# A change to a kernel

A Trainium2 kernel in raw Bass for eight cores. Each change is traced through the code before it is run; then its result is given, and at the end why.

## The inputs

From the reference program:

~~~python
kernel_name = 'mk_recurrent_d1_jaxref_1024_852f9b'
~~~

The reference program's inputs, by name, type and shape, before any split over the cores:

~~~text
L0_attn_x: float32 [8, 4096, 1024]
L0_attn_ln_gamma: float32 [1024]
L0_attn_ln_beta: float32 [1024]
L0_attn_in_proj_w: float32 [1024, 4096]
L0_attn_conv_w: float32 [2048, 1, 4]
L0_attn_conv_b: float32 [2048]
L0_attn_x_proj_w: float32 [2048, 32]
L0_attn_dt_proj_w: float32 [2048, 2048]
L0_attn_dt_proj_b: float32 [2048]
L0_attn_A_log: float32 [2048, 16]
L0_attn_D_param: float32 [2048]
L0_attn_out_proj_w: float32 [2048, 1024]
L0_ffn_weight: float32 [1024, 1024]
L0_ffn_aux_weight1: float32 [1024, 1024]
L0_ffn_aux_weight2: float32 [1024, 1024]
L0_ffn_bias: float32 [1024]
~~~

## The kernel

This version passes the check below. Parts that the changes do not touch are left out, as marked.

~~~python
import numpy as np
import ml_dtypes
from contextlib import ExitStack
import concourse.bass as bass
import concourse.mybir as mybir
from concourse.bass_utils import run_bass_kernel_spmd
F32 = mybir.dt.float32
BF16 = mybir.dt.bfloat16
AF = mybir.ActivationFunctionType
ALU = mybir.AluOpType
D, DI, S, T = 1024, 2048, 16, 4096
NJ, NK = DI // 128, D // 128
TS = 1024
HT = TS // 2
NCH = T // TS
NQ = NCH * NJ
NT = T // 128
TT = TS // 128
EPS = 1e-5
CLAMP = 20.0
P_CB, P_DTB, P_GAM, P_BET, P_D = 0, 16, 32, 40, 48
C_EPS, C_EPS2, C_ONE, C_CL = 0, 1, 2, 3
NW = 2 * NK * 128
LNJ = (0, 1, 3, 4, 9, 10, 12, 14)
LNT = tuple(j + 1 for j in LNJ)
LATE = ((0,) * 9 + (3, 1) + (0,) * 5,
        (0, 0, 3, 3, 1, 3, 3, 1, 0, 3, 1, 3, 3, 1, 3, 0))
MJ = (1, 2, 3, 4)
OJ = tuple(range(5, 16))
NO = len(OJ)
def items(j):
    if j < 7:
        return [j]
    if j == 7:
        return [7, 8]
    return [j + 1] if j < 15 else []
class Slot:
    def __init__(self, q):
        c, j = divmod(q, NJ)
        self.c, self.j, self.q = c, j, q
        front = c < NCH - 1
        self.its = [(c + 1) * NJ + i for i in items(j)] if front else []
        self.ln = c < NCH - 2 and j in LNJ
        self.lt = c < NCH - 2 and j in LNT
        self.n = (c + 2) * TT + LNJ.index(j) if self.ln else None
        self.nt = (c + 2) * TT + LNT.index(j) if self.lt else None
        two = len(self.its) == 2
        spill = front and j == 8
        last = front and j == NJ - 1
        b = LATE[c < NCH - 2][j] if front else 0
        self.p_d = 4 if last else 3 if spill else b - 1
        self.a_d = (self.p_d + 4, self.p_d + 6)
        k = self.p_d + 7
        self.a_sp = (k, k + 1, k + 2)
        self.v_mx = max(11, k + 3) if front else 11
        if last:
            self.p_t, self.a_xh, self.a_xn = 10, (13, 14), 15
        else:
            self.p_t, self.a_xh, self.a_xn = 4 + b, (9 + b // 2, 10 + b // 2), \
                11 + b // 2
        if self.lt:
            self.p_u, self.p_v, self.a_u = 9 + b // 2, 11 + b // 2, 12 + b // 2
            self.a_v, self.p_z, self.a_z = 15, 16, 19
        elif spill:
            self.p_u, self.p_v, self.a_u = 10, 12, 14
            self.a_v, self.p_z, self.a_z = 15, 16, 19
        elif two:
            self.p_u, self.p_v, self.a_u, self.a_v = 13, 16, 16, 20
            self.p_z = self.a_z = None
        else:
            self.p_u, self.p_v, self.a_u = 3 + b, 6 + b, 7 + b
            self.a_v = self.p_z = max(11, 10 + b)
            self.a_z = self.a_v + 4
        self.two, self.spill, self.last = two, spill, last
def z_of(q):
    s = Slot(q)
    if s.c == NCH - 1 or s.j == 0:
        return None
    if s.last:
        return (s.c + 2) * NJ - 1
    return s.its[0] - 1
def bank_order():
    for n in range(TT):
        yield "T", n
    for i in range(NJ):
        yield "u", i
        yield "z", i
        yield "v", i
        if i % 2 == 0 and i:
            yield "T", TT + i // 2 - 1
    yield "x", 0
    yield "d", 0
    yield "T", 2 * TT - 1
    for q in range(NQ):
        c, j = divmod(q, NJ)
        if c < NCH - 1 and j == NJ - 1:
            yield "x", c + 1
        if q + 1 < NQ:
            yield "d", q + 1
        if c < NCH - 2 and j in LNT:
            yield "T", (c + 2) * TT + LNT.index(j)
        if c < NCH - 1:
            its = [(c + 1) * NJ + i for i in items(j)]
            if j == 8:
                yield "z", its[0] - 1
            for i in its:
                yield "u", i
                yield "v", i
                if len(its) < 2 or i == its[0]:
                    yield "z", i
        elif j in MJ:
            for m in range(4):
                yield "m", 4 * (j - 1) + m
        elif j in OJ:
            yield "f", OJ.index(j)
            yield "s", OJ.index(j)
def bank_set(kind, n):
    if kind == "u" and n < NJ:
        return 0
    if kind == "z" and n < NJ or kind == "T" and n < 2 * TT:
        return 1
    return 2 if kind == "x" and n == 0 else 3
def number_groups():
    made, grp = [0] * 4, {}
    for key in bank_order():
        grp[key] = made[bank_set(*key)]
        made[bank_set(*key)] += 1
    return grp
GRP = number_groups()
def build_program():
    nc = bass.Bass("TRN2", target_bir_lowering=False,
                   dynamic_dma_scratch_size=1024)
    def din(name, shape, dt=F32):
        return nc.dram_tensor(name, list(shape), dt, kind="ExternalInput").ap()
    x_tm = din("x_tm", [T, D])
    win_t = din("win_t", [NJ, 128, NW])
    wdt_t = din("wdt_t", [NJ, 128, DI])
    wz_t = din("wz_t", [40, 128, D])
    xpw_t = din("xpw_t", [128, NJ * S])
    cw_t = din("cw_t", [128, 4 * NJ])
    alog_t = din("alog_t", [128, NJ * S])
    prm_t = din("prm_t", [128, 64])
    fb_t = din("fb_t", [3, D])
    msk_t = din("msk_t", [3, 3])
    idb_t = din("idb_t", [128, 128], BF16)
    out_tm = nc.dram_tensor("out_tm", [T, D], F32, kind="ExternalOutput").ap()
    def scr(name, shape, dt=BF16):
        return nc.dram_tensor(name, list(shape), dt, kind="Internal").ap()
    win_sp = scr("win_sp", [NJ, 128, NW])
# ... lines 150 to 152 left out
    fb_sp = scr("fb_sp", [3, D])
    xn_sp = scr("xn_sp", [128, NT, D])
    xh_sp = scr("xh_sp", [128, NCH, TT * D])
    sz_sp = scr("sz_sp", [128, NJ, T])
    b_sp = scr("b_sp", [NCH, S, TS])
    yb_sp = scr("yb_sp", [128, NT, NJ, 128])
    with ExitStack() as stack:
        e = stack.enter_context
        def sb(name, shape, dt=BF16):
            return e(nc.sbuf_tensor(name, list(shape), dt))
# ... lines 163 to 204 left out
        psf = e(nc.psum_tensor("psf", [128, 4096], F32))
        blk = e(nc.Block())
        def prmv(i):
            return prm[:, i:i + 1]
        def cl(i):
            return cells[:, i:i + 1]
        dab = [psf[:, i * TS:(i + 1) * TS] for i in range(2)]
        yps = psf[:, 2 * TS:3 * TS]
        def bank(p, kind, n):
            b = 2 * bank_set(kind, n) + p
            return psf[:, b * HT:(b + 1) * HT]
        def b_sem(sm, p, kind, n):
            return sm[2 * bank_set(kind, n) + p]
        x0 = brep.rearrange("p s t -> p (s t)").bitcast(F32).rearrange(
            "p (n d) -> p n d", n=TT)
# ... lines 220 to 241 left out
        xnt = brep[:, 8:12].rearrange("p s t -> p (s t)").rearrange(
            "p (n k t) -> p n k t", n=4, k=NK)
        def sem(name):
            return e(nc.semaphore(name))
        def sems(name, n=2):
            return [sem(f"{name}{i}") for i in range(n)]
        c_ld = sem("c_ld")
        v_c, g_c, a_c = sem("v_c"), sem("g_c"), sem("a_c")
        p_b, e_b = sems("p_b", 8), sems("e_b", 8)
        d_x0, d_x = sems("d_x0", TT), sems("d_x")
        v_st, a_lr, a_rr, v_nm, a_mu, a_mr, a_nm = (sem(n) for n in (
            "v_st", "a_lr", "a_rr", "v_nm", "a_mu", "a_mr", "a_nm"))
        v_bs, v_c2, g_s = sem("v_bs"), sem("v_c2"), sem("g_s")
        d_xns, d_xhs, d_xh = sems("d_xns"), sem("d_xhs"), sem("d_xh")
        d_wi, v_cw = sems("d_wi", 3), sem("v_cw")
        d_wis, d_win = sems("d_wis"), sems("d_win")
        d_wds, d_wdt = sem("d_wds"), sem("d_wdt")
        g_cd, d_cds, d_cd = sem("g_cd"), sem("d_cds"), sem("d_cd")
        d_wst, a_wz, d_wzs = sem("d_wst"), sem("a_wz"), sem("d_wzs")
        d_fbs, d_fb = sem("d_fbs"), sem("d_fb")
        a_hi, a_ho = sem("a_hi"), sem("a_ho")
        d_szs, d_sz = sems("d_szs"), sem("d_sz")
        d_bst, d_br = sems("d_bst"), sems("d_br", 4)
        a_n0 = sem("a_n0")
        a_rl, a_ex, a_ln = sem("a_rl"), sem("a_ex"), sem("a_ln")
        v_dl, a_zs = sem("v_dl"), sem("a_zs")
        g_w, g_b, a_da, v_h, a_hs = (sem(n) for n in (
            "g_w", "g_b", "a_da", "v_h", "a_hs"))
        p_y, p_ud, v_yb, d_yb = (sem(n) for n in (
            "p_y", "p_ud", "v_yb", "d_yb"))
        d_w3, d_wt, d_wo = sem("d_w3"), sems("d_wt"), sem("d_wo")
        d_ybt, d_xnt, d_xo = sems("d_ybt", 4), sems("d_xnt", 4), sems("d_xo", 4)
        d_out = sems("d_out", 4)
        d_xno, d_ybs, d_xos, d_outs = (sem(n) for n in (
            "d_xno", "d_ybs", "d_xos", "d_outs"))
        a_sis, v_ts, g_xs = sem("a_sis"), sem("v_ts"), sem("g_xs")
        p_f, a_th, a_si, p_s, v_t, g_x = (sem(n) for n in (
            "p_f", "a_th", "a_si", "p_s", "v_t", "g_x"))
        def filled(h, i, kind, n):
            h.wait_ge(b_sem(p_b, i, kind, n), GRP[kind, n] + 1)
        def read_out(h, i, kind, n):
            h.wait_ge(b_sem(e_b, i, kind, n), GRP[kind, n] + 1)
        def lnf_of(n):
            return n % 2 if n < TT else 1
        def pieces(q):
            return [p for p in (2 * (q - 28), 2 * (q - 28) + 1) if 0 <= p < 40]
        @blk.sync
        def _(h):
            for t, src in ((prm, prm_t), (cw, cw_t), (idb, idb_t),
                           (msk, msk_t), (fbx[0:3, 0:D], fb_t),
                           (wst[:, 0:NJ * S], xpw_t)):
                h.dma_start(out=t[:] if src is not fb_t else t,
                            in_=src).then_inc(c_ld, 16)
            h.dma_start(out=aneg.rearrange("p j s -> p (j s)"),
                        in_=alog_t).then_inc(c_ld, 16)
            def load_w(i):
                h.dma_start(out=wsg[i % 3], in_=win_t[i] if i < NJ else
                            wdt_t[i - NJ]).then_inc(d_wi[i % 3], 16)
            def load_x(n):
                if n >= 2 * TT + 2:
                    h.wait_ge(a_nm, n - 2 * TT - 1)
                elif n >= TT + 2:
                    h.wait_ge(v_nm, n - 1)
                h.dma_start(out=xb[:, n % 2, :], in_=x_tm[
                    n * 128:(n + 1) * 128, :]).then_inc(d_x[n % 2], 16)
            def store_ln(n):
                read_out(h, 1, "T", n)
                h.dma_start(out=xn_sp[:, n, :], in_=lnf[:, lnf_of(n)].rearrange(
                    "p k t -> p (k t)")).then_inc(d_xns[lnf_of(n)], 16)
                if n >= TT:
                    read_out(h, 0, "T", n)
                    c, t = divmod(n, TT)
                    h.dma_start(out=xh_sp[:, c, t * D:(t + 1) * D],
                                in_=lnf[:, 0].rearrange(
                                    "p k t -> p (k t)")).then_inc(d_xhs, 16)
            def load_xh(c):
                h.wait_ge(d_xhs, 16 * TT * c)
                filled(h, 1, "z", c * NJ - 1)
                h.dma_start(out=xh.rearrange("p a k t -> p (a k t)"),
                            in_=xh_sp[:, c, :]).then_inc(d_xh, 16)
            def store_sz(i):
                c, j = divmod(i, NJ)
                if i >= NJ:
                    h.wait_ge(a_zs, i - NJ + 1)
                for p in range(2):
                    if i < NJ:
                        read_out(h, p, "z", i)
                    h.dma_start(out=sz_sp[:, j, c * TS + p * HT:
                                          c * TS + (p + 1) * HT],
                                in_=szo[:, p, :]).then_inc(d_szs[p], 16)
            def load_sz(q):
                c, j = divmod(q, NJ)
                for p in range(2):
                    h.wait_ge(d_szs[p], 16 * (q + 1))
                if q:
                    h.wait_ge(v_yb, q)
                h.dma_start(out=szr[:], in_=sz_sp[
                    :, j, c * TS:(c + 1) * TS]).then_inc(d_sz, 16)
            def store_b(c):
                for p in range(2):
                    read_out(h, p, "x", c)
                    h.dma_start(out=b_sp[c, :, p * HT:(p + 1) * HT],
                                in_=bsb[:, p, :]).then_inc(d_bst[p], 16)
                for p in range(2):
                    h.wait_ge(d_bst[p], 16 * (c + 1))
            def load_b(c, g):
                if c:
                    h.wait_ge(g_b, 8 * (NJ * c - 1) + 2 * (g + 1))
                h.dma_start(
                    out=brep[:, 4 * g:4 * g + 4, :].rearrange(
                        "p s t -> p (s t)"),
                    in_=b_sp[c, 4 * g:4 * g + 4, :].rearrange(
                        "(o s) t -> o (s t)", o=1).broadcast_to(
                            [128, 4 * TS])).then_inc(d_br[g], 16)
            def load_item(i):
                filled(h, 1, "z", i - 2)
                h.wait_ge(d_wis[i % 2], 16 * 8)
                h.dma_start(out=win[:, i % 2].rearrange(
                    "p a k m -> p (a k m)"),
                    in_=win_sp[i % NJ]).then_inc(d_win[i % 2], 16)
            def load_cd(i):
                h.wait_ge(d_cds, 16 * 4)
                if i > NJ:
                    filled(h, 1, "v", i - 1)
                h.dma_start(out=cdg.rearrange("p i c -> p (i c)"),
                            in_=cd_sp[:, i % NJ, :]).then_inc(d_cd, 16)
            def store_y(q):
                c, j = divmod(q, NJ)
                h.wait_ge(v_yb, q + 1)
                h.dma_start(out=yb_sp[:, c * TT:(c + 1) * TT, j, :],
                            in_=yb.rearrange("p (n t) -> p n t", n=TT)
                            ).then_inc(d_yb, 16)
# ... lines 374 to 402 left out
            nst = 0
            def stage(src):
                nonlocal nst
                if nst:
                    h.wait_ge(a_wz, nst)
                else:
                    h.wait_ge(v_c, 1)
                h.dma_start(out=wst[:], in_=src).then_inc(d_wst, 16)
                nst += 1
            stage(wdt_t[1][:, 0:D])
            load_cd(NJ)
            store_sz(NJ - 1)
            h.wait_ge(v_cw, NJ + 1)
            h.dma_start(out=wdt_sp[0], in_=wdt.rearrange(
                "p k m -> p (k m)")).then_inc(d_wds, 16)
            store_b(0)
            for g in range(4):
                load_b(0, g)
            load_sz(0)
            stage(wdt_t[1][:, D:2 * D])
            store_ln(2 * TT - 1)
            load_xh(1)
            load_item(NJ)
            def load_os(o):
                if o == 0:
                    filled(h, 1, "m", 2 * NK - 1)
                    h.wait_ge(d_yb, 16 * (NCH - 1) * NJ)
                    for p in range(2):
                        h.wait_ge(d_szs[p], 16 * NQ)
                    h.wait_ge(a_wz, 30 + 40)
                if o >= 2:
                    filled(h, 1, "s", o - 2)
                h.dma_start(out=xns[o % 2].rearrange("p k t -> p (k t)"),
                            in_=xn_sp[:, o, :]).then_inc(d_xno, 16)
                h.dma_start(out=ybs[:, o % 2].rearrange("p j t -> p (j t)"),
                            in_=yb_sp[:, o].rearrange("p j t -> p (j t)")
                            ).then_inc(d_ybs, 16)
            def load_xos(o):
                if o:
                    h.wait_ge(d_outs, 16 * o)
                h.dma_start(out=xos[:], in_=x_tm[
                    o * 128:(o + 1) * 128, :]).then_inc(d_xos, 16)
            def store_os(o):
                h.wait_ge(g_xs, o + 1)
                h.dma_start(out=out_tm[o * 128:(o + 1) * 128, :],
                            in_=xos[:]).then_inc(d_outs, 16)
                if o + 1 < NO:
                    load_xos(o + 1)
            def store_wdt(t):
                h.wait_ge(a_wz, 2 * t)
                h.dma_start(out=wdt_sp[t], in_=wdt.rearrange(
                    "p k m -> p (k m)")).then_inc(d_wds, 16)
            def store_wz(p):
                h.wait_ge(a_wz, 30 + p + 1)
                h.dma_start(out=wz_sp[p], in_=wcb[:]).then_inc(d_wzs, 16)
            store_wdt(1)
            xnx = 2 * TT
            load_x(xnx)
            xnx += 1
            for q in range(NQ):
                s = Slot(q)
                c, j = s.c, s.j
                if q + 2 < NJ:
                    stage(wdt_t[q + 2][:, 0:D])
                if pieces(q):
                    stage(wz_t[pieces(q)[0]])
                if s.two:
                    load_item(s.its[1])
                if s.spill:
                    load_cd(s.its[0])
# ... lines 473 to 506 left out
                if s.its and s.its[-1] % NJ != NJ - 1:
                    load_item(s.its[-1] + 1)
                if c < NCH - 2 and j == NJ - 1:
                    load_xh(c + 2)
                    load_item((c + 2) * NJ)
                    load_cd((c + 2) * NJ)
                if q + 2 < NJ:
                    store_wdt(q + 2)
                if c == NCH - 1:
                    if j == 0:
                        h.wait_ge(d_wzs, 16 * 40)
                        h.wait_ge(d_xhs, 16 * (NT - TT))
                        h.wait_ge(d_xns[0], 16 * TT // 2)
                        h.wait_ge(d_xns[1], 16 * (NT - TT // 2))
                        for k in range(NK):
                            h.dma_start(out=w3[:, k, :],
                                        in_=wz_sp[k]).then_inc(d_w3, 16)
                        filled(h, 1, "v", NQ - 1)
                        filled(h, 1, "z", NQ - 1)
                        h.wait_ge(d_fbs, 16)
                        h.dma_start(out=fb3, in_=fb_sp).then_inc(d_fb, 16)
                        for m in range(2):
                            h.dma_start(out=win[:, m, 0].rearrange(
                                "p k m -> p (k m)"),
                                in_=wz_sp[NK + m]).then_inc(d_wt[m], 16)
                        h.wait_ge(p_ud, (NCH - 1) * NJ)
                        for k in range(NJ):
                            h.dma_start(out=wout[:, k, :],
                                        in_=wz_sp[24 + k]).then_inc(d_wo, 16)
                    if j in MJ:
                        for m in range(4 * (j - 1), 4 * j):
                            if m + 2 < 2 * NK:
                                filled(h, 1, "m", m)
                                h.dma_start(out=win[:, m % 2, 0].rearrange(
                                    "p k m -> p (k m)"),
                                    in_=wz_sp[NK + m + 2]).then_inc(
                                        d_wt[m % 2], 16)
                    if j in OJ:
                        load_os(OJ.index(j))
                        if j == OJ[0]:
                            load_xos(0)
                    if j - 1 in OJ:
                        store_os(OJ.index(j - 1))
            store_y(NQ - 1)
            store_os(NO - 1)
            def load_o(o):
                t = NO + o
                if o == 0:
                    h.wait_ge(g_b, 8 * NQ)
                if o >= 4:
                    h.wait_ge(p_f, 2 * (o - 3))
                    h.wait_ge(p_s, 2 * (o - 3))
                h.dma_start(out=xnt[:, o % 4].rearrange("p k t -> p (k t)"),
                            in_=xn_sp[:, t, :]).then_inc(d_xnt[o % 4], 16)
                if o == 0:
                    h.wait_ge(d_yb, 16 * (NQ - 1))
                if t == (NCH - 1) * TT:
                    h.wait_ge(d_yb, 16 * NQ)
                h.dma_start(out=ybt[:, o % 4].rearrange("p j t -> p (j t)"),
                            in_=yb_sp[:, t].rearrange("p j t -> p (j t)")
                            ).then_inc(d_ybt[o % 4], 16)
                if o == 0:
                    h.wait_ge(p_ud, NQ)
                if o >= 4:
                    h.wait_ge(d_out[o % 4], 16 * (o // 4))
                h.dma_start(out=xo[:, o % 4, :], in_=x_tm[
                    t * 128:(t + 1) * 128, :]).then_inc(d_xo[o % 4], 16)
            for o in range(2):
                load_o(o)
            for o in range(NT - NO):
                if o + 2 < NT - NO:
                    load_o(o + 2)
                h.wait_ge(g_x, o + 1)
                t = NO + o
                h.dma_start(out=out_tm[t * 128:(t + 1) * 128, :],
                            in_=xo[:, o % 4, :]).then_inc(d_out[o % 4], 16)
            for p in range(4):
                h.wait_ge(d_out[p], 16 * ((NT - NO - p + 3) // 4))
            h.wait_ge(d_outs, 16 * NO)
        @blk.vector
        def _(h):
# ... lines 588 to 596 left out
            def stats(n, src):
                for p in range(2):
                    i = h.bn_stats(bst[:, n % 2, p, :],
                                   src[:, p * HT:(p + 1) * HT])
                i.then_inc(v_bs, 1)
                h.wait_ge(v_bs, n + 1)
                h.bn_aggr(st[:, n, :], bst[:, n % 2].rearrange(
                    "p a b -> p (a b)")).then_inc(v_st, 1)
            def norm(n, src):
                h.wait_ge(a_rr, n + 1)
                h.wait_ge(v_st, n + 1)
                for p in range(2):
                    if n:
                        filled(h, p, "T", n - 1)
                    i = h.tensor_scalar(
                        ln_tm[:, p, :], src, st[:, n, 0:1],
                        rr[:, n, 1 - p:2 - p], ALU.subtract, ALU.mult)
                i.then_inc(v_nm, 1)
# ... lines 615 to 626 left out
            def cast(i):
                h.wait_ge(d_wi[i % 3], 16 * (i // 3 + 1))
                if i < NJ:
                    if i >= 2:
                        filled(h, 1, "z", i - 2)
                        h.wait_ge(d_wis[i % 2], 16 * (i // 2))
                    dst = win[:, i % 2].rearrange("p a k m -> p (a k m)")
                else:
                    dst = wdt.rearrange("p k m -> p (k m)")
                h.tensor_copy(dst, wsg[i % 3]).then_inc(v_cw, 1)
# ... lines 637 to 645 left out
                def bias_step(i):
                    nonlocal nb
                    i.then_inc(v_c2, 1)
                    nb += 1
                    h.wait_ge(v_c2, nb)
# ... lines 651 to 674 left out
            def delta(d):
                h.wait_ge(a_ln, d + 1)
                h.tensor_tensor(dl[:, d % 2, :], dl[:, d % 2, :], sp[:],
                                ALU.max).then_inc(v_dl, 1)
            def gate(q):
                h.wait_ge(p_ud, q + 1)
                h.wait_ge(p_y, S * (q + 1))
                h.wait_ge(d_sz, 16 * (q + 1))
                if q:
                    h.wait_ge(d_yb, 16 * q)
                h.tensor_tensor(yb[:], yps, szr[:], ALU.mult).then_inc(v_yb, 1)
            def product(o, p):
                filled(h, p, "s", o)
                h.wait_ge(a_sis, o + 1)
                g = gts[:, p * HT:(p + 1) * HT]
                h.tensor_tensor(g, bank(p, "s", o), g, ALU.mult).then_inc(
                    b_sem(e_b, p, "s", o), 1)
            delta(0)
            tile_xh(2 * TT - 1)
            for q in range(NQ):
                sl = Slot(q)
                c, j, n = sl.c, sl.j, sl.n
                for s in range(S):
                    m = q * S + s
                    h.wait_ge(a_da, m + 1)
                    if s % 2 == 0:
                        h.wait_ge(g_b, m // 2 + 1)
                    if m >= 8:
                        h.wait_ge(p_y, m - 7)
                        if m % 4 == 0 and m // 4 - 2 < (NCH - 1) * NJ * 4:
                            h.wait_ge(a_hs, m // 4 - 1)
                    if c and s % 4 == 0:
                        h.wait_ge(a_hs, 4 * (q - NJ) + s // 4 + 1)
                    h.tensor_tensor_scan(
                        hb[:, m % 8, :], dab[m % 2], pbf[
                            :, m // 2 % 3, s % 2, :],
                        0.0 if c == 0 else hst[:, j, s:s + 1],
                        ALU.mult, ALU.add).then_inc(v_h, 1)
                    if s == 1 and q:
                        gate(q - 1)
                    if s == 1 and sl.ln:
                        h.wait_ge(d_x[n % 2], 16 * ((n - TT) // 2 + 1))
                        stats(n, xb[:, n % 2, :])
                    if q + 1 < NQ and s == sl.v_mx:
                        delta(q + 1)
                    if c == NCH - 1 and j in OJ and s in (14, 15):
                        product(OJ.index(j), s - 14)
            gate(NQ - 1)
            for o in range(NT - NO):
                h.wait_ge(a_si, o + 1)
                for p in range(2):
                    b = 4 + 2 * (o % 2) + p
                    g = gt[:, o % 2, p * HT:(p + 1) * HT]
                    h.wait_ge(p_s, 2 * o + p + 1)
                    h.tensor_tensor(g, psf[:, b * HT:(b + 1) * HT], g,
                                    ALU.mult).then_inc(v_t, 1)
        @blk.scalar
        def _(h):
            h.wait_ge(c_ld, 16 * 7)
            an = aneg.rearrange("p j s -> p (j s)")
            h.activation(an, an, AF.Exp).then_inc(a_c, 1)
            h.wait_ge(v_c, 1)
            def roots(n):
                h.wait_ge(v_st, n + 1)
                h.activation(lr[:, n, 0:1], st[:, n, 1:2], AF.Ln,
                             bias=cl(C_EPS))
                h.activation(lr[:, n, 1:2], st[:, n, 1:2], AF.Ln,
                             bias=cl(C_EPS2), scale=1.0 + EPS).then_inc(
                                 a_lr, 1)
                h.wait_ge(a_lr, n + 1)
                h.activation(rr[:, n, :], lr[:, n, :], AF.Exp,
                             scale=-0.5).then_inc(a_rr, 1)
            def tile_xh(n, k0=0, k1=NK):
                if k0 == 0:
                    filled(h, 0, "T", n)
                if n < TT:
                    dst = xh[:, n]
                else:
                    dst = lnf[:, 0]
                    if k0 == 0:
# ... lines 755 to 762 left out
            def mean_r(n, k):
                if k == 0:
                    h.wait_ge(a_rr, n + 1)
                    h.activation(nmr[:, n, :], rr[:, n, :], AF.Identity,
                                 scale=st[:, n, 0:1]).then_inc(a_mu, 1)
                else:
                    h.wait_ge(a_mu, n - 2 * TT + 1)
                    h.activation(nmr[:, n, :], nmr[:, n, :], AF.Identity,
                                 scale=-1.0).then_inc(a_mr, 1)
            def norm(n, p):
                h.wait_ge(a_mr, n - 2 * TT + 1)
                filled(h, p, "T", n - 1)
                h.activation(ln_tm[:, p, :], xb[:, n % 2, :], AF.Identity,
                             bias=nmr[:, n, 1 - p:2 - p],
                             scale=rr[:, n, 1 - p:2 - p]).then_inc(
                                 a_nm if p else a_n0, 1)
            def tile_xn(n):
                filled(h, 1, "T", n)
                if n >= TT:
                    h.wait_ge(d_xns[1], 16 * (n - TT // 2))
                elif n >= 2:
                    h.wait_ge(d_xns[n % 2], 16 * (n // 2))
                h.activation(lnf[:, lnf_of(n)].rearrange("p k t -> p (k t)"),
                             bank(1, "T", n).bitcast(BF16), AF.Copy).then_inc(b_sem(e_b, 1, "T", n), 1)
# ... lines 787 to 805 left out
            def z_out(i):
                for p in range(2):
                    filled(h, p, "z", i)
                    if i:
                        h.wait_ge(d_szs[p], 16 * i)
                    h.activation(szo[:, p, :], bank(p, "z", i), AF.Silu).then_inc(
                        b_sem(e_b, p, "z", i), 1)
            def z_raw(i, p):
                filled(h, p, "z", i)
                if i > NJ:
                    h.wait_ge(a_zs, i - NJ)
                h.activation(zf[:, p, :], bank(p, "z", i),
                             AF.Identity).then_inc(b_sem(e_b, p, "z", i), 1)
            def z_silu(i):
                for p in range(2):
                    read_out(h, p, "z", i)
                    h.wait_ge(d_szs[p], 16 * i)
                h.activation(szo.rearrange("p a t -> p (a t)"),
                             zf.rearrange("p a t -> p (a t)"),
                             AF.Silu).then_inc(a_zs, 1)
# ... lines 826 to 835 left out
            def b_out(c, p):
                filled(h, p, "x", c)
                if c:
                    h.wait_ge(d_bst[p], 16 * c)
                h.activation(bsb[:, p, :], bank(p, "x", c)[0:S, :],
                             AF.Copy).then_inc(b_sem(e_b, p, "x", c), 1)
# ... lines 842 to 905 left out
            def keep(g):
                q, k = divmod(g, 4)
                h.wait_ge(v_h, 4 * g + 4)
                h.activation(hst[:, q % NJ, 4 * k:4 * k + 4],
                             hb[:, 4 * (g % 2):4 * (g % 2) + 4, TS - 1],
                             AF.Copy).then_inc(a_hs, 1)
            def conv_wdt(t, k):
                if k == 0:
                    filled(h, 1, "d", t - 1)
                    h.wait_ge(d_wds, 16 * t)
                h.wait_ge(d_wst, 16 * (2 * t - 1 + k))
                h.activation(wdt[:, 8 * k:8 * k + 8, :].rearrange(
                    "p k m -> p (k m)"), wst[:], AF.Copy).then_inc(a_wz, 1)
            def ffn_w_out(m):
                dst = vv if m < NK else mm
                for p in range(2):
                    filled(h, p, "m", m)
                    h.activation(dst[:, m % NK, p * HT:(p + 1) * HT],
                                 bank(p, "m", m), AF.Copy).then_inc(b_sem(e_b, p, "m", m), 1)
            def conv_wz(p):
                h.wait_ge(d_wst, 16 * (30 + p + 1))
                if p:
                    h.wait_ge(d_wzs, 16 * p)
                h.activation(wcb[:], wst[:], AF.Copy).then_inc(a_wz, 1)
            def ffn_out(o):
                if o:
                    h.wait_ge(g_xs, o)
                for p in range(2):
                    filled(h, p, "f", o)
                    h.activation(gts[:, p * HT:(p + 1) * HT],
                                 bank(p, "f", o), AF.Tanh).then_inc(
                                     b_sem(e_b, p, "f", o), 1)
                for p in range(2):
                    read_out(h, p, "f", o)
                h.activation(gts, gts, AF.Silu).then_inc(a_sis, 1)
            conv_wdt(1, 0)
            sl = None
            for q in range(NQ):
                pv, sl = sl, Slot(q)
                c, j, n, nt, its = sl.c, sl.j, sl.n, sl.nt, sl.its
                for s in range(S):
                    m = q * S + s
                    decay(q, s)
                    if m >= 5 and m % 4 == 1 and m // 4 - 1 < (
                            NCH - 1) * NJ * 4:
                        keep(m // 4 - 1)
                    if q == 0 and s == 2:
# ... lines 953 to 970 left out
                    if sl.lt and s in sl.a_xh:
                        k = sl.a_xh.index(s)
                        tile_xh(nt, 4 * k, 4 * k + 4)
                    if sl.lt and s == sl.a_xn:
# ... lines 975 to 977 left out
                    if q + 1 < NQ:
                        if s in sl.a_d:
                            dt_out(q + 1, sl.a_d.index(s))
                        if s in sl.a_sp:
                            sp_step(q + 1, sl.a_sp.index(s))
                    if sl.two:
                        i = its[0]
                        if s in (8, 9):
                            u_out(i, s - 8)
                        if s == 10:
                            v_out(i)
                            z_silu(i - 1)
                        if s in (14, 15):
                            z_raw(i, s - 14)
                    elif sl.spill and s in (11, 12):
                        z_raw(its[0] - 1, s - 11)
                    if its and s in (sl.a_u, sl.a_u + 1):
                        u_out(its[-1], s - sl.a_u)
                    if its and s == sl.a_v:
                        v_out(its[-1])
                        if z_of(q) is not None:
                            z_silu(z_of(q))
                    if its and not sl.two and s in (sl.a_z, sl.a_z + 1):
                        z_raw(its[-1], s - sl.a_z)
                    if sl.last and s == 7:
                        z_silu(z_of(q))
                    if q + 2 < NJ and s in (12, 15):
                        conv_wdt(q + 2, (s - 12) // 3)
                    if pieces(q) and s in (4, 14):
                        conv_wz(pieces(q)[(s - 4) // 10])
                    if c == NCH - 1 and j - 1 in MJ and s == 1:
                        ffn_w_out(4 * (j - 1) - 1)
                    if c == NCH - 1 and j in MJ and s in (8, 11, 14):
                        ffn_w_out(4 * (j - 1) + (s - 8) // 3)
                    if c == NCH - 1 and j in OJ and s == 11:
                        ffn_out(OJ.index(j))
            for o in range(NT - NO):
                if o >= 2:
                    h.wait_ge(g_x, o - 1)
                if o == 0:
                    h.wait_ge(p_ud, NQ)
                for p in range(2):
                    h.wait_ge(p_f, 2 * o + p + 1)
                    b = 2 * (o % 2) + p
                    h.activation(gt[:, o % 2, p * HT:(p + 1) * HT],
                                 psf[:, b * HT:(b + 1) * HT],
                                 AF.Tanh).then_inc(a_th, 1)
                h.wait_ge(a_th, 2 * (o + 1))
                h.activation(gt[:, o % 2, :], gt[:, o % 2, :],
                             AF.Silu).then_inc(a_si, 1)
        @blk.tensor
        def _(h):
            def fill(p, kind, n):
                if GRP[kind, n]:
                    h.wait_ge(b_sem(e_b, p, kind, n), GRP[kind, n])
            def tile_t(n):
                if n < 2 * TT:
                    h.wait_ge(v_nm, n + 1)
                else:
                    h.wait_ge(a_n0, n - 2 * TT + 1)
                    h.wait_ge(a_nm, n - 2 * TT + 1)
                for p in range(2):
                    fill(p, "T", n)
                    for k in range(NK):
                        i = h.transpose(bank(p, "T", n).bitcast(BF16)[:, k * 128:(k + 1) * 128],
                                        ln_tm[:, p, k * 128:(k + 1) * 128],
                                        idb[:])
                    i.then_inc(b_sem(p_b, p, "T", n), 1)
            def in_proj(kind, i, p):
                if p == 0 and kind == "u":
                    if i < NJ:
                        h.wait_ge(v_cw, i + 1)
                    else:
                        h.wait_ge(d_win[i % 2], 16 * (i // 2 - NJ // 2 + 1))
                        h.wait_ge(d_xh, 16 * (i // NJ))
                fill(p, kind, i)
                for k in range(NK):
                    x = h.matmul(bank(p, kind, i).rearrange("p (a t) -> p a t", a=4),
                                 win[:, i % 2, 0 if kind == "u" else 1, k, :],
                                 xh[:, 4 * p:4 * p + 4, k, :],
                                 start=(k == 0), stop=(k == NK - 1))
                x.then_inc(b_sem(p_b, p, kind, i), 1)
# ... lines 1060 to 1075 left out
            def x_proj(c, p):
                read_out(h, p, "v", c * NJ + NJ - 1)
                fill(p, "x", c)
                for k in range(NJ):
                    x = h.matmul(bank(p, "x", c)[0:S, :], xp3[:, k, :],
                                 uc[:, c % 2, k, p * HT:(p + 1) * HT],
                                 start=(k == 0), stop=(k == NJ - 1))
                x.then_inc(b_sem(p_b, p, "x", c), 1)
            def x_part(k):
                for p in range(2):
                    read_out(h, p, "v", k)
                    x = h.matmul(bank(p, "x", 0)[0:S, :], xp3[:, k, :],
                                 uc[:, 0, k, p * HT:(p + 1) * HT],
                                 start=(k == 0), stop=(k == NJ - 1))
                    if k == NJ - 1:
                        x.then_inc(b_sem(p_b, p, "x", 0), 1)
# ... lines 1092 to 1115 left out
                        x.then_inc(p_ud, 1)
                x.then_inc(p_y, 1)
            def y_first(q):
                c, j = divmod(q, NJ)
                if q:
                    h.wait_ge(v_yb, q)
                else:
                    for p in range(2):
                        read_out(h, p, "x", 0)
                for p in range(2):
                    h.matmul(yps[:, p * HT:(p + 1) * HT], ddg[:, j, :],
                             uc[:, c % 2, j, p * HT:(p + 1) * HT],
                             start=True, stop=False)
            def ffn_w(m):
                h.wait_ge(d_wt[m % 2], 16 * (m // 2 + 1))
                if m == 0:
                    h.wait_ge(d_w3, 16 * NK)
                for p in range(2):
                    if m == NK:
                        read_out(h, 0, "m", NK - 1)
                        read_out(h, 1, "m", NK - 1)
                    fill(p, "m", m)
                    for k in range(NK):
                        x = h.matmul(bank(p, "m", m), win[:, m % 2, 0, k, :],
                                     (w3 if m < NK else vv)[
                                         :, k, p * HT:(p + 1) * HT],
                                     start=(k == 0), stop=(k == NK - 1))
                    x.then_inc(b_sem(p_b, p, "m", m), 1)
            def ffn_tile(o):
                if o == 0:
                    h.wait_ge(d_fb, 16)
                    for p in range(2):
                        read_out(h, p, "m", 2 * NK - 1)
                h.wait_ge(d_xno, 16 * (o + 1))
                for p in range(2):
                    fill(p, "f", o)
                    for k in range(NK):
                        h.matmul(bank(p, "f", o), xns[o % 2][:, k, :],
                                 mm[:, k, p * HT:(p + 1) * HT],
                                 start=(k == 0), stop=False)
                    h.matmul(bank(p, "f", o), one3[:],
                             fb3[:, p * HT:(p + 1) * HT], start=False,
                             stop=True).then_inc(b_sem(p_b, p, "f", o), 1)
            def out_tile(o):
                if o == 0:
                    h.wait_ge(d_wo, 16 * NJ)
                h.wait_ge(d_ybs, 16 * (o + 1))
                for p in range(2):
                    fill(p, "s", o)
                    for k in range(NJ):
                        h.matmul(bank(p, "s", o), ybs[:, o % 2, k, :],
                                 wout[:, k, p * HT:(p + 1) * HT],
                                 start=(k == 0), stop=False)
                    for k in range(4):
                        x = h.matmul(
                            bank(p, "s", o)[:, k * 128:(k + 1) * 128],
                            xns[o % 2][:, 4 * p + k, :], idb[:], start=False,
                            stop=(k == 3))
                    x.then_inc(b_sem(p_b, p, "s", o), 1)
            h.wait_ge(c_ld, 16 * 7)
            h.wait_ge(v_c, 1)
            for n in range(TT):
                tile_t(n)
            for p in range(2):
                read_out(h, p, "T", TT - 1)
            for i in range(NJ):
                for kind in ("u", "z"):
                    for p in range(2):
                        in_proj(kind, i, p)
                for p in range(2):
                    conv(i, p)
                if i:
                    x_part(i - 1)
                if i % 2 == 0 and i:
                    tile_t(TT + i // 2 - 1)
            x_part(NJ - 1)
            for p in range(2):
                dt_proj(0, p)
            tile_t(2 * TT - 1)
            h.wait_ge(g_c, 1)
            sl = None
            for q in range(NQ):
# ... lines 1198 to 1202 left out
                y_first(q)
                for s in range(S):
                    y_sum(q, s)
                    if pv and pv.two and s + 16 in (pv.p_v, pv.p_v + 1):
                        conv(pv.its[1], s + 16 - pv.p_v)
                    if sl.last and s in (1, 2):
                        x_proj(c + 1, s - 1)
                    if q + 1 < NQ and sl.p_d >= 0 and s in (
                            sl.p_d, sl.p_d + 1):
                        dt_proj(q + 1, s - sl.p_d)
                    if sl.lt and s == sl.p_t:
                        tile_t(sl.nt)
                    if sl.two:
                        i = its[0]
                        if s in (4, 5):
                            in_proj("u", i, s - 4)
                        if s in (7, 8):
                            conv(i, s - 7)
                        if s == 10:
                            in_proj("z", i, 0)
                            in_proj("z", i, 1)
                    if sl.spill and s == 7:
                        in_proj("z", its[0] - 1, 0)
                        in_proj("z", its[0] - 1, 1)
                    if its and s in (sl.p_u, sl.p_u + 1):
                        in_proj("u", its[-1], s - sl.p_u)
                    if its and s in (sl.p_v, sl.p_v + 1):
                        conv(its[-1], s - sl.p_v)
                    if its and not sl.two and s == sl.p_z:
                        in_proj("z", its[-1], 0)
                        in_proj("z", its[-1], 1)
                    if c == NCH - 1 and j in MJ and s in (4, 7, 10, 13):
                        ffn_w(4 * (j - 1) + (s - 4) // 3)
                    if c == NCH - 1 and j in OJ and s == 8:
                        ffn_tile(OJ.index(j))
                    if c == NCH - 1 and j in OJ and s == 11:
                        out_tile(OJ.index(j))
                if its and not sl.two and sl.p_z == S:
                    for p in range(2):
                        in_proj("z", its[-1], p)
            h.wait_ge(d_wo, 16 * NJ)
            h.wait_ge(d_fb, 16)
            for p in range(2):
                read_out(h, p, "s", NO - 1)
            for o in range(NT - NO):
                h.wait_ge(d_xnt[o % 4], 16 * (o // 4 + 1))
                if o < 2:
                    h.wait_ge(a_da, NQ * S)
                    h.wait_ge(v_h, NQ * S)
                else:
                    h.wait_ge(a_th, 2 * (o - 1))
                for p in range(2):
                    b = 2 * (o % 2) + p
                    for k in range(NK):
                        h.matmul(psf[:, b * HT:(b + 1) * HT], xnt[:, o % 4, k],
                                 mm[:, k, p * HT:(p + 1) * HT],
                                 start=(k == 0), stop=False)
                    h.matmul(psf[:, b * HT:(b + 1) * HT], one3[:],
                             fb3[:, p * HT:(p + 1) * HT], start=False,
                             stop=True).then_inc(p_f, 1)
                h.wait_ge(d_ybt[o % 4], 16 * (o // 4 + 1))
                if o == 0:
                    h.wait_ge(v_yb, NQ)
                elif o >= 2:
                    h.wait_ge(v_t, 2 * (o - 1))
                for p in range(2):
                    b = 4 + 2 * (o % 2) + p
                    for k in range(NJ):
                        h.matmul(psf[:, b * HT:(b + 1) * HT], ybt[:, o % 4, k],
                                 wout[:, k, p * HT:(p + 1) * HT],
# ... lines 1273 to 1280 left out
        def _(h):
# ... lines 1282 to 1298 left out
            h.wait_ge(a_c, 1)
            an = aneg.rearrange("p j s -> p (j s)")
            h.tensor_scalar(an, an, -1.0, None, ALU.mult).then_inc(g_c, 1)
            def w_mul(d):
                c, j = divmod(d, NJ)
                h.wait_ge(v_dl, d + 1)
                if d >= 2:
                    h.wait_ge(g_b, 8 * (d - 1))
                if d < 2:
                    h.wait_ge(d_fbs, 16)
                h.tensor_tensor(wu[:, d % 2, :], dl[:, d % 2, :],
                                uc[:, c % 2, j, :], ALU.mult).then_inc(g_w, 1)
            def add_x(o):
                for p in range(2):
                    read_out(h, p, "s", o)
                h.wait_ge(d_xos, 16 * (o + 1))
                h.tensor_tensor(xos[:], xos[:], gts, ALU.add).then_inc(
                    g_xs, 1)
            w_mul(0)
            for q in range(NQ):
                c, j = divmod(q, NJ)
                h.wait_ge(g_w, q + 1)
                for k in range(8):
                    m = q * S + 2 * k
                    if j == 0 and k % 2 == 0:
                        h.wait_ge(d_br[k // 2], 16 * (c + 1))
                    if m >= 6:
                        h.wait_ge(v_h, m - 4)
                    h.tensor_tensor(
                        pbf[:, m // 2 % 3], wu[:, q % 2, None, :].broadcast_to(
                            [128, 2, TS]),
                        brep[:, 2 * k:2 * k + 2, :], ALU.mult).then_inc(
                            g_b, 1)
                    if c == NCH - 1 and k == 3 and j - 1 in OJ:
                        add_x(OJ.index(j - 1))
                if q + 1 < NQ:
                    w_mul(q + 1)
            add_x(NO - 1)
            for o in range(NT - NO):
                h.wait_ge(v_t, 2 * (o + 1))
                h.wait_ge(d_xo[o % 4], 16 * (o // 4 + 1))
                h.tensor_tensor(xo[:, o % 4, :], xo[:, o % 4, :],
                                gt[:, o % 2, :], ALU.add).then_inc(g_x, 1)
    return nc
_CACHE = {}
def _get_program():
    if "nc" not in _CACHE:
        _CACHE["nc"] = build_program()
    return _CACHE["nc"]
def kernel(L0_attn_x, L0_attn_ln_gamma, L0_attn_ln_beta, L0_attn_in_proj_w,
           L0_attn_conv_w, L0_attn_conv_b, L0_attn_x_proj_w, L0_attn_dt_proj_w,
           L0_attn_dt_proj_b, L0_attn_A_log, L0_attn_D_param, L0_attn_out_proj_w,
           L0_ffn_weight, L0_ffn_aux_weight1, L0_ffn_aux_weight2, L0_ffn_bias):
    f32 = np.float32
    def lay(a):
        return np.ascontiguousarray(a, dtype=f32)
    def vec_t(v, nt):
        return lay(np.asarray(v, f32).reshape(nt, 128).T)
    def tiles_t(w):
        kk, m = w.shape[0] // 128, w.shape[1] // 128
        return lay(w.reshape(kk, 128, m, 128).transpose(2, 1, 0, 3)).reshape(
            m, 128, kk * 128)
    x = np.asarray(L0_attn_x, f32)
    B = x.shape[0]
    prm = np.zeros((128, 64), f32)
    prm[:, 0:16] = vec_t(L0_attn_conv_b, NJ)
    prm[:, 16:32] = vec_t(L0_attn_dt_proj_b, NJ)
    prm[:, 32:40] = vec_t(L0_attn_ln_gamma, NK)
# ... lines 1367 to 1397 left out
    res = run_bass_kernel_spmd(nc, in_maps, core_ids=list(range(B)))
    return np.stack([np.asarray(res.results[b]["out_tm"]) for b in range(B)],
                    axis=0)
~~~

## The check

Each version is built for the chip and then run in the instruction-level simulator with its race detector on. The run must end, and the outputs must be finite and agree with the reference within bounds. A version can fail by a data race, a semaphore race, a deadlock, NaN or inf, wrong values, a read of memory that it has not written, or a refusal by the build. The simulator fills memory that was never written with NaN and refuses most reads of bytes that still belong to an earlier tile.

## Change 1, to the kernel above

~~~diff
--- before.py
+++ after.py
@@ -27,13 +27,15 @@
         (0, 0, 3, 3, 1, 3, 3, 1, 0, 3, 1, 3, 3, 1, 3, 0))
 MJ = (1, 2, 3, 4)
 OJ = tuple(range(5, 16))
-NO = len(OJ)
+NO = 2 * len(OJ)
 def items(j):
     if j < 7:
         return [j]
     if j == 7:
         return [7, 8]
     return [j + 1] if j < 15 else []
+def tiles(j):
+    return (2 * (j - OJ[0]), 2 * (j - OJ[0]) + 1) if j in OJ else ()
 class Slot:
     def __init__(self, q):
         c, j = divmod(q, NJ)
@@ -112,8 +114,9 @@
             for m in range(4):
                 yield "m", 4 * (j - 1) + m
         elif j in OJ:
-            yield "f", OJ.index(j)
-            yield "s", OJ.index(j)
+            for o in tiles(j):
+                yield "f", o
+                yield "s", o
 def bank_set(kind, n):
     if kind == "u" and n < NJ:
         return 0
@@ -541,12 +544,14 @@
                                     "p k m -> p (k m)"),
                                     in_=wz_sp[NK + m + 2]).then_inc(
                                         d_wt[m % 2], 16)
+                    for o in tiles(j):
+                        load_os(o)
+                    if j == OJ[0]:
+                        load_xos(0)
+                    if j - 1 in OJ:
+                        store_os(tiles(j - 1)[1])
                     if j in OJ:
-                        load_os(OJ.index(j))
-                        if j == OJ[0]:
-                            load_xos(0)
-                    if j - 1 in OJ:
-                        store_os(OJ.index(j - 1))
+                        store_os(tiles(j)[0])
             store_y(NQ - 1)
             store_os(NO - 1)
             def load_o(o):
@@ -717,8 +722,13 @@
                         stats(n, xb[:, n % 2, :])
                     if q + 1 < NQ and s == sl.v_mx:
                         delta(q + 1)
-                    if c == NCH - 1 and j in OJ and s in (14, 15):
-                        product(OJ.index(j), s - 14)
+                    if c == NCH - 1 and j in OJ and s in (9, 10):
+                        product(tiles(j)[0], s - 9)
+                    if c == NCH - 1 and j in OJ and s == 15:
+                        product(tiles(j)[1], 0)
+                    if c == NCH - 1 and j - 1 in OJ and s == 0:
+                        product(tiles(j - 1)[1], 1)
+            product(NO - 1, 1)
             gate(NQ - 1)
             for o in range(NT - NO):
                 h.wait_ge(a_si, o + 1)
@@ -1009,8 +1019,8 @@
                         ffn_w_out(4 * (j - 1) - 1)
                     if c == NCH - 1 and j in MJ and s in (8, 11, 14):
                         ffn_w_out(4 * (j - 1) + (s - 8) // 3)
-                    if c == NCH - 1 and j in OJ and s == 11:
-                        ffn_out(OJ.index(j))
+                    if c == NCH - 1 and j in OJ and s in (6, 13):
+                        ffn_out(tiles(j)[s // 13])
             for o in range(NT - NO):
                 if o >= 2:
                     h.wait_ge(g_x, o - 1)
@@ -1233,10 +1243,10 @@
                         in_proj("z", its[-1], 1)
                     if c == NCH - 1 and j in MJ and s in (4, 7, 10, 13):
                         ffn_w(4 * (j - 1) + (s - 4) // 3)
-                    if c == NCH - 1 and j in OJ and s == 8:
-                        ffn_tile(OJ.index(j))
-                    if c == NCH - 1 and j in OJ and s == 11:
-                        out_tile(OJ.index(j))
+                    if c == NCH - 1 and j in OJ and s in (3, 10):
+                        ffn_tile(tiles(j)[s // 10])
+                    if c == NCH - 1 and j in OJ and s in (6, 13):
+                        out_tile(tiles(j)[s // 13])
                 if its and not sl.two and sl.p_z == S:
                     for p in range(2):
                         in_proj("z", its[-1], p)
@@ -1329,8 +1339,10 @@
                             [128, 2, TS]),
                         brep[:, 2 * k:2 * k + 2, :], ALU.mult).then_inc(
                             g_b, 1)
-                    if c == NCH - 1 and k == 3 and j - 1 in OJ:
-                        add_x(OJ.index(j - 1))
+                    if c == NCH - 1 and k == 2 and j - 1 in OJ:
+                        add_x(tiles(j - 1)[1])
+                if c == NCH - 1 and j in OJ:
+                    add_x(tiles(j)[0])
                 if q + 1 < NQ:
                     w_mul(q + 1)
             add_x(NO - 1)
~~~

### Trace

1. The diff, hunk by hunk.
   - Hunk 1: `NO` goes 11 to 22. `tiles(j)` returns (0,1) for j=5, (2,3) for j=6, up to (20,21) for j=15.
   - Hunk 2: `bank_order` yields f,s,f,s per slot (bank set 3, banks 6 and 7).
   - Hunk 3: sync issues two `load_os` per slot (`xns`, `ybs`, `d_xno`, `d_ybs`). It then stores the odd tile of the slot before and the even tile of this slot (`g_xs`, `d_outs`, `d_xos`).
   - Hunk 4: vector runs `product` at s=9, 10, 15 and at s=0 of the next slot, plus `product(NO - 1, 1)` after the loop (`gts`, `e_b`).
   - Hunk 5: scalar runs `ffn_out` at s=6 and 13 (`gts`, `a_sis`).
   - Hunk 6: tensor runs `ffn_tile` at s=3 and 10, `out_tile` at s=6 and 13.
   - Hunk 7: gpsimd runs `add_x` of the old odd tile after k=2 and of the even tile after k=7 (`g_xs`).

2. Hunk 1, the indices. `tiles(j)[s // 13]` gives 0 at s=6 and 1 at s=13; `tiles(j)[s // 10]` gives 0 at s=3 and 1 at s=10. The tail has NT-NO=10 tiles, t=22..31. Its final `d_out` waits are 16*((10-p+3)//4) = 48, 48, 32, 32, and o=0..9 gives 3, 3, 2, 2 stores. The counts agree. In `load_o`, t=24 is `(NCH - 1) * TT`, now o=2, and the 16*NQ wait is still reached. For o=0,1 the first-three-chunk tiles 22, 23 are covered by the 16*(NQ-1) wait. This closes.

3. Hunk 2, group order. For a last-chunk slot the order is d(q+1), f even, s even, f odd, s odd. The tensor queue issues f at 3, s at 6, f at 10, s at 13. `dt_proj(q+1)` cannot go through the printed call because p_d=-1 there, so its place lies in the omitted lines 1198-1202. If it precedes s=3, the order matches `GRP`. Each `fill` waits for the preceding reader of the same bank, so groups alternate properly.

4. Hunks 4 to 7: can the engines wait in a circle? Middle slot j=6, tiles 2 and 3, with tile 1 pending.
   - Vector at s=0 does `product(1, 1)`. This needs s1 filled and `a_sis` 2, both from s=13 of the preceding slot.
   - Pool after k=2 runs `add_x(1)` and raises `g_xs` to 2. `d_xos` for tile 1 came from `load_xos(1)`, issued by `store_os(0)` at the end of sync's slot 5.
   - Scalar at s=6 runs `ffn_out(2)`: `g_xs` >= 2 is met, and f2 comes from tensor s=3, which needs `dt_out` at scalar s=3 and 5.
   - Tensor s=6 fills s2 after the Tanh reads of f2. Vector s=9,10 multiplies it. Scan 10 asks `p_y` only for sum s=2.
   - Pool k=7 asks `v_h` only through scan 9; then `add_x(2)` raises `g_xs` to 3, with `d_xos` from `load_xos(2)` after `store_os(1)`.
   - Scalar s=13 waits `g_xs` >= 3. Decay 13 is issued before it, so tensor sum 13 has its scan.
   - Vector s=15 needs decay 15, after `ffn_out(3)`, which depends on nothing later than scan 11.
   No cycle shows in the printed lines.

5. Is `gts` overwritten too soon? `ffn_out(o)` waits `g_xs` >= o, meaning `add_x(o-1)` has completed. `product` waits `a_sis` >= o+1, and `add_x` waits both `e_b` counts. For tile 21, `product(21,0)` is at s=15 and `product(21,1)` follows the loop, before the last `gate`. Sync's `store_y(63)` waits for that gate and `store_os(21)` for `g_xs` 22. `xos` holds one tile: `load_xos(o+1)` waits `d_outs` 16*(o+1), with one store in flight at a time. This buffer is ordered.

6. Hunk 3, `load_os`. At j=5 sync runs `load_os(0)` then `load_os(1)`. The first waits for `m` 15, `d_yb`, `d_szs` and `a_wz`. The second has o=1: `if o >= 2:` is false, so it waits for nothing. The four transfers are issued in a row: `xns[0]`, `ybs` half 0, `xns[1]`, `ybs` half 1. Both `xns` loads end in `.then_inc(d_xno, 16)`, both `ybs` loads in `.then_inc(d_ybs, 16)`.

7. Does the reader's wait identify its own load? `ffn_tile(0)` has `h.wait_ge(d_xno, 16 * (o + 1))`, thus 16, then reads `xns[0]`. With both loads in flight `d_xno` can climb to 32, and the value 16 can be made of increments from either. The Trainium skill's page on DMA says that engines finish independently, that an intermediate count does not tell which bytes landed, and that two in-flight DMAs sharing a semaphore can satisfy a wait meant for the first. It also says completion is not FIFO for one issuing engine. Issue order on sync therefore does not save this wait. The same holds for `out_tile(0)` with `d_ybs` >= 16.

8. Did the earlier version order the two loads? It issued `load_os(1)` a slot later. The omitted lines 473-506 are where the per-slot `store_y` or `load_sz` would lie, and `v_yb` through `gate` would imply that the tensor engine had consumed tile 0. Whatever they hold, they cannot stand between two consecutive calls in the new `for o in tiles(j)` loop.

9. A middle pair and the last one. At j=6, `load_os(2)` waits for s0 filled and `load_os(3)` for s1 filled. At j=6 s1 filled implies that loads 0 and 1 were both consumed, but not that load 2 landed. `ffn_tile(2)` waits 48, the base is 32, and loads 2 and 3 can both be in flight supplying the missing 16. At j=15, loads 20 and 21 repeat it: wait 336 over a base of 320, final value 352. Even-tile waits are ambiguous whenever the pair overlaps; odd-tile waits ask for the full total and are sound.

10. Could a wait on another semaphore separate the pair indirectly? For o=3, `filled(h, 1, "s", 1)` is met by `out_tile(1)` in the slot before and needs nothing from tile 2. For o=1 there is no wait at all. Nothing closes the suspicion. Other split streams in this kernel, such as `d_xnt`, `d_ybt` and `d_wt`, carry one semaphore per buffer; `d_xno` and `d_ybs` are each a single one.

11. Weighing. No cycle and no count mismatch appears. The ambiguous waits on `d_xno` and `d_ybs` follow from the program's structure, first at j=5 of the last chunk, before any numeric effect could be compared. A stale read of `xns[0]` would be its consequence, but the wait itself is the fault met first. The forecast is a semaphore race on `d_xno`.

Verdict before the run: it fails with a semaphore race (chance of passing: 5 in 100).

### Result

The version failed with a semaphore race.

~~~text
SemaphoreRace: PE (I-22936) waits for semaphore $208 d_xno >= 16, which can be met by SP (I-1595) (incremented it to 16) and also by SP (I-1597) (incremented it to 32): on hardware the wait may pass after either.
~~~

## Trying a fix

Steps 6 to 10 found it. SP I-1595 and I-1597 match the `xns` loads of tiles 0 and 1; PE's 16 is `ffn_tile(0)`'s wait. `d_ybs` has the same slip in `out_tile`. Each buffer half needs its own count: `load_os(o + 2)` already waits for the group `"s", o`, so parity semaphores keep the pair in flight.

~~~diff
--- before.py
+++ after.py
@@ -276,6 +276,6 @@
         d_ybt, d_xnt, d_xo = sems("d_ybt", 4), sems("d_xnt", 4), sems("d_xo", 4)
         d_out = sems("d_out", 4)
-        d_xno, d_ybs, d_xos, d_outs = (sem(n) for n in (
-            "d_xno", "d_ybs", "d_xos", "d_outs"))
+        d_xno, d_ybs = sems("d_xno"), sems("d_ybs")
+        d_xos, d_outs = sem("d_xos"), sem("d_outs")
         a_sis, v_ts, g_xs = sem("a_sis"), sem("v_ts"), sem("g_xs")
         p_f, a_th, a_si, p_s, v_t, g_x = (sem(n) for n in (
@@ -437,8 +437,8 @@
                     filled(h, 1, "s", o - 2)
                 h.dma_start(out=xns[o % 2].rearrange("p k t -> p (k t)"),
-                            in_=xn_sp[:, o, :]).then_inc(d_xno, 16)
+                            in_=xn_sp[:, o, :]).then_inc(d_xno[o % 2], 16)
                 h.dma_start(out=ybs[:, o % 2].rearrange("p j t -> p (j t)"),
                             in_=yb_sp[:, o].rearrange("p j t -> p (j t)")
-                            ).then_inc(d_ybs, 16)
+                            ).then_inc(d_ybs[o % 2], 16)
             def load_xos(o):
                 if o:
@@ -1157,5 +1157,5 @@
                     for p in range(2):
                         read_out(h, p, "m", 2 * NK - 1)
-                h.wait_ge(d_xno, 16 * (o + 1))
+                h.wait_ge(d_xno[o % 2], 16 * (o // 2 + 1))
                 for p in range(2):
                     fill(p, "f", o)
@@ -1170,5 +1170,5 @@
                 if o == 0:
                     h.wait_ge(d_wo, 16 * NJ)
-                h.wait_ge(d_ybs, 16 * (o + 1))
+                h.wait_ge(d_ybs[o % 2], 16 * (o // 2 + 1))
                 for p in range(2):
                     fill(p, "s", o)
~~~

Tile o counts 16 * (o // 2 + 1) on its parity, and the next load on that semaphore follows the tensor engine's wait through `"s", o`. Each of the four semaphores ends at 176. Two more semaphores should fit within the 256 on the core, of which some are reserved. The remaining risk is in left-out lines: tile 1's buffers are now loaded one slot earlier and may share bytes with something live, or a queue order there may close a circle. The printed waits show neither. Chance of passing: 84 in 100.

The patched version passed the check.

The run confirms that separate counts per parity close both waits, on `d_xno` and on `d_ybs`; the patched version was not run on a chip. The patch cures the fault and gives up nothing of the change: both tiles of a pair still load together. It costs two more semaphores. The risks left open in the forecast, shared bytes and a circle in left-out lines, did not show. The `d_ybs` hunks were not tested alone.

## Why change 1 failed

By the Trainium skill's DMA page, engines post their own increments and two transfers in flight on one semaphore can fill a wait meant for the first. Before the change consecutive loads were a slot apart; what ordered them is not fully printed. With the pair split, load o+2 is issued only after tile o's wait has passed. A chip could be harmed: `ffn_tile(0)` could read `xns[0]` before all of it landed (not run).

The trace in hindsight. The forecast was right and the cause is the one reported; steps 6 and 7 decided it. Step 8 rested on left-out lines for the earlier version's order, and step 3 on the unseen place of `dt_proj`; the verdict needed neither. Step 9's remark that odd-tile waits are sound rests on left-out lines as well: among the printed waits, load o+1 waits only for the group `"s", o - 1`, so nothing printed orders it after tile o's wait. The pass of the patched version also settles, for the simulator, the doubt of steps 4 and 5 over a circular wait and over `gts` and `xos`, since the patch touches only the semaphores of the `xns` and `ybs` loads.

To carry over. When a change brings two DMA loads of one stream into flight together, check that each in-flight buffer has its own semaphore, or that the reader waits for the total of both loads, since a wait for the first load's count on a shared one can be met by the second's increments.
